# A change to a kernel

A Trainium2 kernel in raw Bass. Each change is traced through the code before it is run; then its result is given, and at the end why.

## The inputs

From the reference program:

~~~python
kernel_name = 'mk_gnn_ffn_d2_gnn_r32_024f51'
~~~

The reference program's inputs, by name, type and shape:

~~~text
x: float32 [3125, 256]
src: int32 [50000]
dst: int32 [50000]
edge_attr_32: float32 [50000, 32]
L0_gnn_We0: float32 [32, 64]
L0_gnn_be0: float32 [64]
L0_gnn_We1: float32 [32, 64]
L0_gnn_be1: float32 [64]
L0_gnn_Wo0: float32 [256]
L0_gnn_bo0: float32 []
L0_gnn_Wo1: float32 [256]
L0_gnn_bo1: float32 []
L0_gnn_Wg0: float32 [256, 256]
L0_gnn_as0: float32 [4, 64]
L0_gnn_ad0: float32 [4, 64]
L0_gnn_Wge0: float32 [64, 256]
L0_gnn_ae0: float32 [4, 64]
L0_gnn_bg0: float32 [256]
L0_gnn_Wg1: float32 [256, 256]
L0_gnn_as1: float32 [1, 256]
L0_gnn_ad1: float32 [1, 256]
L0_gnn_Wge1: float32 [64, 256]
L0_gnn_ae1: float32 [1, 256]
L0_gnn_bg1: float32 [256]
L0_ffn_gate_w: float32 [256, 8]
L0_ffn_gate_b: float32 [8]
L0_ffn_w1: float32 [8, 256, 1024]
L0_ffn_b1: float32 [8, 1024]
L0_ffn_w2: float32 [8, 1024, 256]
L0_ffn_b2: float32 [8, 256]
L1_gnn_lin_w: float32 [1, 256]
L1_gnn_lin_b: float32 [1]
L1_ffn_W_fx: float32 [256, 512]
L1_ffn_b_fx: float32 [512]
L1_ffn_W_x: float32 [256, 512]
L1_ffn_b_x: float32 [512]
L1_ffn_W_slice: float32 [64, 64]
L1_ffn_b_slice: float32 [64]
L1_ffn_W_q: float32 [64, 64]
L1_ffn_W_k: float32 [64, 64]
L1_ffn_W_v: float32 [64, 64]
L1_ffn_W_out: float32 [512, 256]
L1_ffn_b_out: float32 [256]
L1_ffn_temperature: float32 [1, 8, 1, 1]
~~~

## The kernel

This version passes the check below. Parts that the changes do not touch are left out, as marked.

~~~python
from contextlib import ExitStack
import concourse.bass as bass
from concourse import mybir
P = 128
N, E, D = 3125, 50000, 256
NB = -(-N // P)
NP = NB * P
RING = 14
ET = -(-(-(-E // P)) // RING) * RING
EP = ET * P
SPLIT = 9
ED, PH = 32, 64
HEADS = (4, 1)
SW = 8
ROW = 260
# ... lines 16 to 20 left out
SH, SD, SG = 8, 64, 64
ALU = mybir.AluOpType
ACT = mybir.ActivationFunctionType
AX = mybir.AxisListType.X
F32, I32, F16, BF16 = mybir.dt.float32, mybir.dt.int32, mybir.dt.float16, mybir.dt.bfloat16
def after(count):
    return count + 1
class Linked:
    def __init__(self, eng, sem, base=0):
        self.eng, self.sem, self.base, self.n = eng, sem, base, 0
    def __call__(self, instruction):
        self.n += 1
        instruction.then_inc(self.sem, 1)
        self.eng.wait_ge(self.sem, after(self.base + self.n))
class Space:
    def __init__(self, nc, ctx, tag):
        self.nc, self.ctx, self.tag, self.sems, self.from_zero = nc, ctx, tag, [], []
# ... lines 38 to 40 left out
    def block(self):
        self.arm()
        self.nc.all_engine_barrier()
        return self.nc.Block()
    def arm(self):
        for sem in self.sems:
            self.nc.gpsimd.sem_inc(sem, 1)
    def sb(self, name, shape, dt=F32):
        return self.ctx.enter_context(self.nc.sbuf_tensor(f"{self.tag}_{name}", shape, dt))
    def ps(self, name, shape=(P, 512), dt=F32):
        return self.ctx.enter_context(self.nc.psum_tensor(f"{self.tag}_{name}", list(shape), dt))
    def sem(self, name):
        self.sems.append(self.nc.alloc_semaphore(f"{self.tag}_{name}"))
        return self.sems[-1]
    def pool_sem(self, name):
        self.from_zero.append(self.nc.alloc_semaphore(f"{self.tag}_{name}"))
        return self.from_zero[-1]
# ... lines 58 to 60 left out
def across(row, width):
    return row.rearrange("(a n) -> a n", a=1).to_broadcast([P, width])
def constants(nc, g):
    with ExitStack() as ctx:
# ... lines 65 to 67 left out
        with s.block() as block:
            @block.gpsimd
            def _(pool):
                link = Linked(pool, made)
                link(pool.memset(g.ident[:, :], 0.0))
                link(pool.affine_select(out=g.ident[:, :], in_=g.ident[:, :], compare_op=ALU.not_equal,
                                        fill=1.0, base=0, pattern=[[-1, P]], channel_multiplier=1))
                for tri, base in ((g.tri_upto, 0), (g.tri_below, -1)):
                    link(pool.memset(tri[:, :], 1.0))
                    link(pool.affine_select(out=tri[:, :], in_=tri[:, :], compare_op=ALU.is_ge, fill=0.0,
                                            base=base, pattern=[[1, P]], channel_multiplier=-1))
                link(pool.iota(g.count[:, :], pattern=[[1, P]], base=0, channel_multiplier=0,
                               allow_small_or_imprecise_dtypes=True))
            @block.vector
            def _(dve):
                nc.vector.memset(g.ones[:, :], 1.0)
                nc.vector.memset(zero[:, :], 0.0).then_inc(filled, 1)
            @block.sync
            def _(sp):
                sp.wait_ge(filled, after(1))
                sp.dma_start(g.edge_fill.rearrange("(p j) c -> p (j c)", p=P)[:, 0:2048], zero[:, :]).then_inc(filled, 16)
                sp.dma_start(g.edge_fill.rearrange("(p j) c -> p (j c)", p=P)[:, 2048:ET * SW],
                             zero[:, 0:ET * SW - 2048]).then_inc(filled, 16)
                per = NE * SLOTS * D // P // 2048
                for k in range(per):
                    sp.dma_start(g.expert_in.rearrange("(p j) c -> p (j c)", p=P)[:, k * 2048:(k + 1) * 2048],
                                 zero[:, :]).then_inc(filled, 16)
                sp.wait_ge(filled, after(1 + 16 * (2 + per)))
def graph_tables(nc, g, io):
    with ExitStack() as ctx:
        s = Space(nc, ctx, "grf")
        GRP = 8
        dst_i = s.sb("dst_i", [P, ET], I32)
        digit = s.sb("digit", [P, ET], I32)
        low, high = s.sb("low", [P, ET], F16), s.sb("high", [P, ET], F16)
        count16 = s.sb("count16", [P, P], F16)
        oh_low = s.sb("oh_low", [P, 2 * GRP, P], F16)
        oh_high = s.sb("oh_high", [P, 2 * GRP, NB], F16)
        zero16 = s.sb("zero16", [P, P], F16)
        total, upto = s.sb("total", [P, NB]), s.sb("upto", [P, NB])
        t0, t1 = s.sb("t0", [P, NB]), s.sb("t1", [P, NB])
        hist, prefix = s.ps("hist"), s.ps("prefix")
# ... lines 110 to 115 stand in the diff
                group(2 * m + 1, 1)
            assert ET // GRP % 2
            group(ET // GRP - 1, 0)
        with s.block() as block:
            @block.sync
# ... lines 121 to 126 stand in the diff
                dve.wait_ge(loaded, after(32))
                link(nc.vector.memset(zero16[:, :], 0.0))
                link(nc.vector.tensor_copy(count16[:, :], g.count[:, :]))
                link(nc.vector.tensor_copy(g.dst_f[:, :], dst_i[:, :]))
                link(nc.vector.tensor_scalar(digit[:, :], dst_i[:, :], P - 1, None, ALU.bitwise_and))
                link(nc.vector.tensor_copy(low[:, :], digit[:, :]))
# ... lines 133 to 138 stand in the diff
                        oh_low[:, half * GRP:(half + 1) * GRP, :], count16[:, :].unsqueeze(1).to_broadcast([P, GRP, P]),
                        low[:, bass.ds(n * GRP, GRP)].unsqueeze(2).to_broadcast([P, GRP, P]), ALU.is_equal)
                    nc.vector.tensor_tensor(
                        oh_high[:, half * GRP:(half + 1) * GRP, :],
                        count16[:, 0:NB].unsqueeze(1).to_broadcast([P, GRP, NB]),
                        high[:, bass.ds(n * GRP, GRP)].unsqueeze(2).to_broadcast([P, GRP, NB]),
                        ALU.is_equal).then_inc(hot, 1)
# ... lines 146 to 148 left out
                dve.wait_ge(summed, after(1))
# ... lines 150 to 174 left out
            def _(act):
                act.wait_ge(table, after(1))
                nc.scalar.activation(t1[:, :], t1[:, :], ACT.Sqrt).then_inc(rooted, 1)
            @block.tensor
            def _(pe):
                pe.wait_ge(hot, after(1))
                nc.tensor.matmul(hist[:, 0:NB], zero16[:, :], oh_high[:, 0, :], start=True, stop=False,
                                 skip_group_check=True)
                def group(n, half):
                    pe.wait_ge(hot, after(n + 1))
# ... lines 185 to 187 left out
                    mm.then_inc(used, 1)
                by_halves(pe, group)
                nc.tensor.matmul(hist[:, 0:NB], zero16[:, :], oh_high[:, 0, :], start=False, stop=True,
                                 skip_group_check=True).then_inc(counted, 1)
                pe.wait_ge(have, after(1))
                nc.tensor.matmul(prefix[:, 0:NB], g.tri_below[:, :], g.indeg[:, :], start=True, stop=True)
                nc.tensor.matmul(prefix[:, 64:64 + NB], g.ones[:, :], g.indeg[:, :], start=True,
                                 stop=True).then_inc(summed, 1)
# ... lines 196 to 201 left out
ROWS_PART = 5
def load_rows(eng, x, rows, came):
    for c, sem in enumerate(came):
        part = slice(c * ROWS_PART, (c + 1) * ROWS_PART)
        eng.dma_start(x[:, part, :], rows.rearrange("(b p) d -> p b d", p=P)[:, part, :]).then_inc(sem, 16)
def rows_sems(s):
    return [s.sem(f"rows{c}") for c in range(NB // ROWS_PART)]
class Norm:
# ... lines 210 to 212 left out
        self.root, self.half, self.rstd = (s.sb(n, [P, NB]) for n in ("root", "half", "rstd"))
        self.varied, self.rooted = s.sem("varied"), s.sem("rooted")
    def on_vector(self, dve, sem, x, came=()):
        for b in range(NB):
            if came and b % ROWS_PART == 0:
                dve.wait_ge(came[b // ROWS_PART], after(16))
            dve.bn_stats(self.stats[:, b, :], x[:, b, :]).then_inc(sem, 1)
        dve.wait_ge(sem, after(NB))
        link = Linked(dve, sem, NB)
# ... lines 222 to 229 left out
    def block(self, dve, out, x, b):
        return dve.tensor_scalar(out, at(x, b), at(self.mean, b), at(self.rstd, b), ALU.subtract, ALU.mult)
# ... lines 232 to 249 left out
def project_nodes(nc, g, io, layer, x_in, normalise):
    H = HEADS[layer]
    F = D // H
    W = D + 2 * H + 1
    with ExitStack() as ctx:
# ... lines 255 to 259 left out
        prod = s.sb("prod", [P, D])
# ... lines 261 to 263 left out
        full = [s.sb(f"row{i}", [P, ROW]) for i in range(2)]
        row = [r[:, 0:H * (F + 1)].rearrange("p (h f) -> p h f", h=H) for r in full]
        sums = s.sb("sums", [P, NB, 2 * H + 1])
        norm = Norm(s) if normalise else None
        turned = [s.ps(f"turned{i}") for i in range(2)]
        prod_ps = [s.ps(f"prod_ps{i}") for i in range(2)]
        rows_came = rows_sems(s)
        wts, linked, link2, wready = (s.sem(n) for n in ("wts", "linked", "link2", "wready"))
# ... lines 272 to 278 stand in the diff
            def _(sp):
                load_rows(sp, x, x_in, rows_came)
                sp.dma_start(w[:, :, 0:D], nm("Wg").rearrange("(p k) n -> p k n", p=P)).then_inc(wts, 16)
                sp.dma_start(wo[:, :], nm("Wo").rearrange("(p k) -> p k", p=P)).then_inc(wts, 16)
                sp.dma_start(a_row[:, 0, :], across(nm("as").rearrange("h f -> (h f)"), D)).then_inc(wts, 16)
                sp.dma_start(a_row[:, 1, :], across(nm("ad").rearrange("h f -> (h f)"), D)).then_inc(wts, 16)
                sp.dma_start(bo[:, :], across(nm("bo"), 1)).then_inc(wts, 16)
                def body(blocks):
                    for b, i, j in blocks:
                        sp.wait_ge(m_read[i], after(j + 1))
# ... lines 289 to 296 stand in the diff
                        sp.wait_ge(kept[i], after(16 * turns))
            @block.vector
            def _(dve):
                if normalise:
                    norm.on_vector(dve, linked, x, rows_came)
                dve.wait_ge(wts, after(80))
                link = Linked(dve, link2)
                for k in range(2):
                    for c in range(2):
                        link(dve.tensor_tensor(prod[:, :], w[:, k, 0:D], a_row[:, c, :], ALU.mult))
                        link(dve.tensor_reduce(w[:, k, D + c * H:D + (c + 1) * H],
                                               prod[:, :].rearrange("p (h f) -> p h f", h=H), AX, ALU.add))
# ... lines 309 to 337 left out
                dve.tensor_copy(g.node_d[:, :, 0:H], sums[:, :, H:2 * H]).then_inc(summed, 1)
            @block.scalar
            def _(act):
                if normalise:
                    norm.on_scalar(act)
                def body(blocks):
                    for b, i, j in blocks:
# ... lines 345 to 348 left out
                        if normalise:
                            act.wait_ge(fed[i], after(j + 1))
                            act.dma_start(g.x_norm[bass.ds(b * P, P), :], xs[i][:, :]).then_inc(kept[i], 16)
                pairs(act, body)
                act.wait_ge(summed, after(1))
                act.activation(g.small_sb[:, :, 4], sums[:, :, 2 * H], ACT.Exp, bias=bo[:, 0:1]).then_inc(tabled, 1)
# ... lines 355 to 374 left out
def edge_terms(s, g, io, banks):
    WIDE = 512
    TURN = 2 * WIDE
    HT = sum(HEADS)
    room, used = g.counts[:, :, :].rearrange("p b n -> p (b n)").bitcast(F32), [0]
    def part(width, rows=P):
        used[0] += width
        return room[0:rows, used[0] - width:used[0]]
# ... lines 383 to 388 left out
    wts, linked, ready = (s.sem(n) for n in ("e_wts", "e_linked", "e_ready"))
    came, stored = ([s.sem(f"e_{n}{i}") for i in range(2)] for n in ("came", "stored"))
# ... lines 391 to 393 left out
    def on_sync(sp):
        for n in range(2):
# ... lines 396 to 399 left out
            sp.dma_start(ae[lo:hi, :], io[f"L0_gnn_ae{n}"].rearrange("h f -> (h f)").rearrange(
                "(a n) -> a n", a=1).to_broadcast([PH, D])).then_inc(wts, 16)
        def load(t, i):
            sp.dma_start(ea[i], io["edge_attr"][:, bass.ds(t * TURN, TURN)]).then_inc(came[i], 16)
        def turn(t, i, load_more):
# ... lines 405 to 408 left out
            sp.dma_start(g.edge_terms[:, bass.ds(t * TURN, TURN)], terms[i]).then_inc(stored[i], 16)
# ... lines 410 to 418 left out
    def on_vector(dve):
        link = Linked(dve, linked)
# ... lines 421 to 428 left out
        def turn(t, i, m):
            dve.wait_ge(stored[i], after(16 * m))
            for k in range(2):
                dve.wait_ge(downed, after(2 * t + k + 1))
                dve.tensor_copy(terms[i][:, k * WIDE:(k + 1) * WIDE], down[k][0:HT, :]).then_inc(copied, 1)
# ... lines 434 to 443 left out
    def on_tensor(pe):
        pe.wait_ge(ready, after(1))
        def hidden(t, i, nth, k, first=False):
            if k == 0:
                pe.wait_ge(came[i], after(16 * nth))
# ... lines 449 to 462 left out
        with pe.Fori(0, turns // 2) as m:
            turn(2 * m + 1, 1, m + 1)
            turn(2 * m + 2, 0, m + 2)
        for k in range(2):
            outcome(turns - 1, k)
        pe.wait_ge(copied, after(2 * turns))
    def over(eng):
# ... lines 470 to 511 stand in the diff
        BANK = 512
        banks = [(c, min(BANK, NP - c)) for c in range(0, NP, BANK)]
        n_act = (len(banks) + 1) // 2
        n_dve = len(banks) // 2
        DEPTH = 3
        HALF = NP // 2
        src_f = s.sb("src_f", [P, ET])
        number = s.sb("number", [P, NP], F16)
        oh_src = s.sb("oh_src", [P, DEPTH, NP], F16)
        oh_dst = s.sb("oh_dst", [P, DEPTH, P], F16)
        count16 = s.sb("count16", [P, P], F16)
        zero16 = s.sb("zero16", [P, P], F16)
# ... lines 524 to 530 stand in the diff
                @block.sync
                def _(sp):
                    edges["sync"](sp)
            @block.gpsimd
# ... lines 535 to 541 stand in the diff
            @block.vector
            def _(dve):
                if edges:
                    edges["vector"](dve)
                link = Linked(dve, linked)
                link(dve.memset(zero16[:, :], 0.0))
                link(dve.tensor_copy(count16[:, :], g.count[:, :]))
                link(dve.tensor_scalar(src_f[:, :], g.src_i[:, :], float(-HALF), None, ALU.add))
                dve.sem_inc(ready, 1)
                dve.wait_ge(numbered, after(1))
# ... lines 552 to 554 left out
                def step(t, b):
                    dve.wait_ge(used, after(t + b))
                    dve.tensor_scalar(at(oh_dst, (t + b) % DEPTH), count16[:, :], at(g.dst_f, t), at(g.minus_base, b),
                                      ALU.subtract, ALU.is_equal)
                    dve.tensor_scalar(at(oh_src, (t + b) % DEPTH), number[:, :], at(src_f, t), None,
                                      ALU.is_equal).then_inc(hot, 1)
                def block_sums(b, more):
# ... lines 562 to 567 left out
                    dve.wait_ge(summed, after(b + 1))
                    for n, (c, width) in enumerate(banks):
                        if n % 2:
                            dve.tensor_copy(g.counts[:, bass.ds(b, 1), c:c + width].rearrange("p a f -> p (a f)"),
                                            acc[n][:, 0:width]).then_inc(dve_read, 1)
# ... lines 573 to 582 left out
            def _(act):
                if edges:
                    edges["scalar"](act)
                    act.sem_inc(act_read, n_act)
                    edges["over"](act)
                with act.Fori(lo, hi) as b:
                    act.wait_ge(summed, after(b + 1))
                    for n, (c, width) in enumerate(banks):
                        if n % 2 == 0:
                            act.activation(g.counts[:, bass.ds(b, 1), c:c + width].rearrange("p a f -> p (a f)"),
                                           acc[n][:, 0:width], ACT.Copy).then_inc(act_read, 1)
            @block.tensor
            def _(pe):
                if edges:
                    edges["tensor"](pe)
                    pe.sem_inc(used, DEPTH - 1)
                pe.wait_ge(ready, after(1))
                with pe.Fori(lo, hi) as b:
                    first, last = bounds(pe, b)
                    for n, (c, width) in enumerate(banks):
# ... lines 603 to 606 left out
                        pe.matmul(acc[n][:, 0:1], zero16[:, 0:P], zero16[:, 0:1], start=True, stop=False,
                                  skip_group_check=True)
                    with pe.Fori(first, last + 1) as t:
                        pe.wait_ge(hot, after(t + b + 1))
# ... lines 611 to 614 left out
                        mm.then_inc(used, 1)
                    for n, (c, width) in enumerate(banks):
                        mm = pe.matmul(acc[n][:, 0:1], zero16[:, 0:P], zero16[:, 0:1], start=False, stop=True,
                                       skip_group_check=True)
                    mm.then_inc(summed, 1)
def edge_weights(nc, g, io, layer):
    H = HEADS[layer]
    first_head = sum(HEADS[:layer])
    chunks = [(c, min(P, ET - c)) for c in range(0, ET, P)]
    with ExitStack() as ctx:
# ... lines 625 to 628 left out
        before, here, tail = dsts[:, 0:ET], dsts[:, ET:], dsts[:, :].bitcast(F32)
        same, fresh = s.sb("same", [P, ET]), s.sb("fresh", [P, ET])
        rows = s.sb("rows", [P, 4, 2 * H])
# ... lines 632 to 638 left out
        loaded, linked = s.sem("loaded"), s.sem("linked")
        summed_up, transposed, chained, returned = (s.sem(n) for n in ("summed_up", "transposed", "chained", "returned"))
        scanned, stored, node_done, spread = (s.sem(n) for n in ("scanned", "stored", "node_done", "spread"))
        gathered, scattered = s.pool_sem("gathered"), s.pool_sem("scattered")
# ... lines 643 to 649 left out
        with s.block() as block:
            @block.sync
            def _(sp):
                sp.dma_start(before, io["dst_after"][0:EP].rearrange("(p j) -> p j", p=P)).then_inc(loaded, 16)
                sp.dma_start(here, io["dst_after"][1:EP + 1].rearrange("(p j) -> p j", p=P)).then_inc(loaded, 16)
# ... lines 655 to 659 left out
                sp.dma_start(pe_all[:, :, :], g.edge_fill.rearrange("(p j) c -> p j c", p=P)).then_inc(spread, 16)
# ... lines 661 to 664 left out
                for i, (c, n) in enumerate(chunks):
                    sp.dma_start(by_tile[i], w_dram.rearrange("(t c) -> t c", t=ET)[c:c + n, :]).then_inc(w_loaded[i], 16)
            @block.gpsimd
            def _(pool):
                pool.wait_ge(stored, after(16))
                for b in range(NB):
                    pool.indirect_dma_start(
                        out=ends[:, b, :], out_offset=None, in_=g.edge_scan,
                        in_offset=bass.IndirectOffsetOnAxis(ap=g.seg_end[:, b:b + 1], axis=0)).then_inc(gathered, 16)
                pool.wait_ge(node_done, after(1))
                for b in range(NB):
                    pool.indirect_dma_start(
                        out=g.edge_fill, out_offset=bass.IndirectOffsetOnAxis(ap=g.seg_start[:, b:b + 1], axis=0),
                        in_=fill[:, b, :], in_offset=None, bounds_check=EP - 1, oob_is_err=False).then_inc(scattered, 16)
            @block.vector
            def _(dve):
# ... lines 681 to 739 left out
                dve.wait_ge(spread, after(16))
# ... lines 741 to 756 left out
            def _(act):
                act.wait_ge(weighed, after(1))
                act.activation(g.w_self[:, :, 0:H], self_v[:, :, :], ACT.Exp).then_inc(exp_done, 1)
                act.wait_ge(weighed, after(2))
                act.activation(v[:, :].rearrange("p (j h) -> p h j", h=H), uh, ACT.Exp).then_inc(exp_done, 1)
# ... lines 762 to 781 left out
def aggregate(nc, g, io, layer, out_dram):
    H = HEADS[layer]
    F = D // H
    R = H * (F + 1)
    with ExitStack() as ctx:
        s = Space(nc, ctx, f"agg{layer}")
        ring = g.ring
        now = [s.sb(f"now{i}", [P, RING], I32) for i in range(2)]
# ... lines 790 to 798 left out
        came = [s.pool_sem(f"came{k}") for k in range(RING)]
        picked, gate, in_order, freed, summed, read, loaded, finished, stored, consts, linked = (
            s.sem(n) for n in ("picked", "gate", "in_order", "freed", "summed", "read", "loaded", "finished", "stored",
                               "consts", "linked"))
        weighed, apart, numbered = s.sem("weighed"), s.sem("apart"), s.sem("numbered")
        hot, used = ([s.sem(f"{n}{k}") for k in range(2)] for n in ("hot", "used"))
# ... lines 805 to 810 left out
        with s.block() as block:
            @block.gpsimd
            def _(pool):
                with pool.Fori(0, ET // (2 * RING)) as j:
                    for i in range(2):
# ... lines 816 to 818 left out
                        for q in range(RING // 2):
                            pool.wait_ge(freed, after((2 * j + i) * (RING // 2) + q + 1))
                            pool.sem_inc(gate, 1)
                            for k in (2 * q, 2 * q + 1):
                                pool.indirect_dma_start(
                                    out=ring[:, k, :], out_offset=None, in_=g.hx_rows,
                                    in_offset=bass.IndirectOffsetOnAxis(ap=now[i][:, k:k + 1], axis=0)
                                ).then_inc(came[k], 16)
            @block.sync
            def _(sp):
                with sp.Fori(0, ET // RING) as j:
                    for k in range(RING):
                        sp.wait_ge(came[k], 16 * (j + 1))
                        sp.sem_inc(in_order, 1)
# ... lines 833 to 874 left out
            def _(dve):
# ... lines 876 to 890 left out
                def sum_block(b, more):
# ... lines 892 to 901 left out
                    base = res[:, 0, :]
# ... lines 903 to 959 left out
        logits, hot, number, work, before = (cube(n) for n in ("logits", "hot", "number", "work", "before"))
# ... lines 961 to 966 left out
        loaded, linked, link2, numbered, shifted, expd, hotted, cumulated, placed = (
            s.sem(n) for n in ("loaded", "linked", "link2", "numbered", "shifted", "expd", "hotted", "cumulated",
                               "placed"))
# ... lines 970 to 972 left out
        flat = lambda c: c[:, :, :].rearrange("p b e -> p (b e)")
        with s.block() as block:
            @block.sync
            def _(sp):
                load_rows(sp, x, g.x_gnn, rows_came)
                sp.dma_start(gw[:, :, :], io["L0_ffn_gate_w"].rearrange("(p k) e -> p k e", p=P)).then_inc(loaded, 16)
                sp.dma_start(gb[:, :], across(io["L0_ffn_gate_b"], NE)).then_inc(loaded, 16)
            @block.gpsimd
            def _(pool):
                pool.iota(number[:, :, :], pattern=[[0, NB], [1, NE]], base=0, channel_multiplier=0,
                          allow_small_or_imprecise_dtypes=True).then_inc(numbered, 1)
                pool.wait_ge(placed, after(1))
                for b in range(NB):
                    pool.indirect_dma_start(
                        out=g.expert_in, out_offset=bass.IndirectOffsetOnAxis(ap=g.slot_in[:, b:b + 1], axis=0),
                        in_=x[:, b, :], in_offset=None, bounds_check=NE * SLOTS - 1, oob_is_err=False).then_inc(sent, 16)
                pool.wait_ge(sent, 16 * NB)
# ... lines 990 to 1082 left out
def experts(nc, g, io):
    KF = FF // P
    Q = SLOTS // P
# ... lines 1086 to 1090 left out
        rows = s.sb("rows", [P, Q, D])
# ... lines 1092 to 1128 left out
            def _(pool):
                with pool.Fori(0, NE) as e:
                    pool.wait_ge(d_read, after(Q * (e + 1)))
                    pool.dma_start(one(out_d, e), y[:, :, :]).then_inc(y_out, 16)
                    pool.wait_ge(y_out, 16 * (e + 1))
                    pool.sem_inc(y_left, 1)
            @block.vector
            def _(dve):
                with dve.Fori(0, NE) as e:
                    dve.wait_ge(b_in, after(16 * (e + 2)))
                    dve.wait_ge(y_left, after(e))
                    for q in range(Q):
                        dve.wait_ge(d_chunk, after(KF * (e + 1)))
                        dve.tensor_tensor(y[:, q, :], down[q][:, 0:D], b2[:, :], ALU.add).then_inc(d_read, 1)
# ... lines 1143 to 1187 left out
def combine(nc, g, io):
    PART = 5
# ... lines 1190 to 1194 left out
        mask = s.sb("mask", [P, PART, D])
        edge = s.sb("edge", [P, 2, PART * D])
        loaded, stored, linked, done, shared, zeroed = (
            s.sem(n) for n in ("loaded", "stored", "linked", "done", "shared", "zeroed"))
# ... lines 1199 to 1228 left out
            def _(act):
                for c in range(parts):
                    act.wait_ge(came_by[c], 16 * PART)
                    for b in range(PART):
                        col = c * PART + b
                        act.activation(y[c % 2][:, b, :], y[c % 2][:, b, :], ACT.Copy,
                                       scale=g.share[:, col:col + 1]).then_inc(shared, 1)
# ... lines 1236 to 1256 left out
        self.h, self.rest = s.sb("h", [P, D]), s.sb("rest", [P, D])
        self.parts = [s.sb(f"parts{i}", [P, 3, D], BF16) for i in range(2)]
        self.dot, self.gate = s.sb("dot", [P, 2]), s.sb("gate", [P, 2])
        self.given, self.linked = s.sem("given"), s.sem("linked")
# ... lines 1261 to 1266 left out
    def on_vector(self, dve, link, i, turn, dis, acc_out, acc_in, came=None):
# ... lines 1268 to 1270 left out
        hi, mid, low = (self.parts[i][:, n, :] for n in range(3))
# ... lines 1272 to 1292 left out
        norm, gate = Norm(s), Gate(s)
# ... lines 1294 to 1324 left out
            def _(act):
                norm.on_scalar(act)
                act.wait_ge(gate.given, after(32))
                pairs(act, lambda blocks: [gate.on_scalar(act, i, j) for b, i, j in blocks])
def hops(nc, g, io):
    CHUNK = 5
    with ExitStack() as ctx:
# ... lines 1332 to 1334 left out
        gate = Gate(s)
# ... lines 1336 to 1339 left out
        kept, saved, came, summed, read = ([s.sem(f"{n}{i}") for i in range(2)] for n in (
            "kept", "saved", "came", "summed", "read"))
        with s.block() as block:
# ... lines 1343 to 1380 left out
            def _(dve):
                dve.wait_ge(gate.given, after(32))
                with dve.Fori(0, HOPS) as k:
                    def body(blocks):
                        for b, i, j in blocks:
# ... lines 1386 to 1395 left out
                            gate.on_vector(dve, link, i, turn, dis, acc[i][:, :], acc[i][:, :],
                                           came=(came[i], after(16 * (turn + 1))))
                    pairs(dve, body)
            @block.scalar
            def _(act):
                act.wait_ge(gate.given, after(32))
                with act.Fori(0, HOPS) as k:
                    pairs(act, lambda blocks: [gate.on_scalar(act, i, k * TURNS[i] + j) for b, i, j in blocks])
            @block.tensor
            def _(pe):
                with pe.Fori(0, HOPS) as k:
                    def body(blocks):
                        for b, i, j in blocks:
                            pe.wait_ge(read[i], after(k * TURNS[i] + j))
                            for t in range(NB):
                                if t % CHUNK == 0:
                                    pe.wait_ge(here[t // CHUNK], 16 * (k + 1))
                                count = g.counts[:, t, bass.ds(b * P, P)]
# ... lines 1414 to 1420 left out
def slice_weights(nc, g, a, io):
    HW = SH * SD
    with ExitStack() as ctx:
# ... lines 1424 to 1431 left out
        loaded, linked, turned, copied, ready, folded = (
            s.sem(n) for n in ("loaded", "linked", "turned", "copied", "ready", "folded"))
        nm = lambda n: io[f"L1_ffn_{n}"]
        with s.block() as block:
            @block.sync
            def _(sp):
                sp.dma_start(a.x[:, :, :], g.x_gcn.rearrange("(b p) d -> p b d", p=P)).then_inc(loaded, 16)
                sp.dma_start(wx[:, :, :], nm("W_x").rearrange("(p k) n -> p k n", p=P)).then_inc(loaded, 16)
                for o in range(2):
                    sp.dma_start(wsl[o * SD:(o + 1) * SD, :], nm("W_slice")).then_inc(loaded, 16)
                with nc.allow_non_contiguous_dma(reason="512 numbers"):
                    sp.dma_start(bx[:, :], nm("b_x").rearrange("(h d) -> d h", h=SH)).then_inc(loaded, 16)
                sp.dma_start(bsl[:, :], across(nm("b_slice"), SG)).then_inc(loaded, 16)
                sp.dma_start(inv_t[:, :], across(nm("temperature").rearrange("a h b c -> (a h b c)"), SH)).then_inc(loaded, 16)
            @block.gpsimd
            def _(pool):
                pool.iota(a.valid[:, :], pattern=[[P, NB]], base=0, channel_multiplier=1,
                          allow_small_or_imprecise_dtypes=True).then_inc(ready, 1)
# ... lines 1450 to 1476 left out
            def _(pe):
# ... lines 1478 to 1486 left out
                for o in range(2):
                    half = slice(o * SD, (o + 1) * SD)
# ... lines 1489 to 1493 left out
def slice_tokens(nc, g, a, io):
    HW = SH * SG
    with ExitStack() as ctx:
# ... lines 1497 to 1506 left out
        bn, linked, summed, zeroed = s.sem("bn"), s.sem("linked"), s.sem("summed"), s.sem("zeroed")
        fed, t_done, t_copied, m_done, m_read, shifted, expd, soft, tok_done = (
# ... lines 1509 to 1513 left out
        with s.block() as block:
            @block.vector
            def _(dve):
# ... lines 1517 to 1524 left out
                def step(block, following):
# ... lines 1526 to 1536 left out
                    dve.wait_ge(expd[i], after(j + 1))
# ... lines 1538 to 1543 left out
                dve.wait_ge(summed, after(1))
# ... lines 1545 to 1547 left out
            def _(act):
# ... lines 1549 to 1554 left out
                def step(block, following):
                    b, i, j = block
                    act.wait_ge(shifted[i], after(j + 1))
                    act.activation(sw[i][:, :], sw[i][:, :], ACT.Exp).then_inc(expd[i], 1)
# ... lines 1559 to 1565 left out
            def _(pe):
# ... lines 1567 to 1598 left out
                mm.then_inc(summed, 1)
def slice_attention(nc, g, a, io):
    with ExitStack() as ctx:
# ... lines 1602 to 1612 left out
        loaded, linked, vec, ten, expd = (s.sem(n) for n in ("loaded", "linked", "vec", "ten", "expd"))
# ... lines 1614 to 1616 left out
        with s.block() as block:
            @block.sync
            def _(sp):
                sp.dma_start(wfx[:, :, :], nm("W_fx").rearrange("(k p) n -> p k n", p=P)).then_inc(loaded, 16)
                sp.dma_start(bfx[:, :], nm("b_fx").rearrange("(a n) -> a n", a=1)).then_inc(loaded, 16)
                for w, n in ((wq, "W_q"), (wk, "W_k"), (wv, "W_v")):
                    sp.dma_start(w[:, :], nm(n)).then_inc(loaded, 16)
                sp.dma_start(wo[:, :, :], nm("W_out").rearrange("(h c) d -> c h d", h=SH)).then_inc(loaded, 16)
            @block.vector
            def _(dve):
# ... lines 1627 to 1651 left out
                dve.wait_ge(expd, after(1))
# ... lines 1653 to 1667 left out
            def _(act):
                act.wait_ge(vec, after(5))
                act.activation(fl(at_), fl(at_), ACT.Exp, scale=float(SD) ** -0.5).then_inc(expd, 1)
# ... lines 1671 to 1705 left out
def slice_output(nc, g, a, io, out):
    with ExitStack() as ctx:
        s = Space(nc, ctx, "out")
        now = [s.sb(f"now{i}", [P, SH * SG]) for i in range(2)]
# ... lines 1710 to 1712 left out
        loaded, linked = s.sem("loaded"), s.sem("linked")
        copied, done, made, stored = ([s.sem(f"{n}{i}") for i in range(2)] for n in ("copied", "done", "made", "stored"))
        with s.block() as block:
            @block.sync
            def _(sp):
                sp.dma_start(bias[:, :], across(io["L1_ffn_b_out"], D)).then_inc(loaded, 16)
                def body(blocks):
                    for b, i, j in blocks:
                        sp.wait_ge(made[i], after(j + 1))
                        sp.dma_start(out[bass.ds(b * P, P), :], y[i][:, :]).then_inc(stored[i], 16)
                pairs(sp, body)
                for i in range(2):
                    sp.wait_ge(stored[i], after(16 * TURNS[i]))
            @block.scalar
            def _(act):
                def body(blocks):
                    for b, i, j in blocks:
                        act.wait_ge(done[i], after(j))
                        act.activation(now[i][:, :], at(a.swt, b), ACT.Copy).then_inc(copied[i], 1)
                pairs(act, body)
            @block.tensor
            def _(pe):
                def body(blocks):
                    for b, i, j in blocks:
                        pe.wait_ge(copied[i], after(j + 1))
                        pe.wait_ge(made[i], after(j))
                        for m in range(4):
                            mm = pe.matmul(acc[i][:, 0:D], now[i][:, m * P:(m + 1) * P], a.v2[:, m, :], start=(m == 0),
                                           stop=(m == 3))
                        mm.then_inc(done[i], 1)
                pairs(pe, body)
            @block.vector
            def _(dve):
                dve.wait_ge(loaded, after(16))
                def body(blocks):
                    for b, i, j in blocks:
                        link = Linked(dve, linked, b)
                        dve.wait_ge(done[i], after(j + 1))
                        dve.wait_ge(stored[i], after(16 * j))
                        link(dve.tensor_tensor(y[i][:, :], acc[i][:, 0:D], bias[:, :], ALU.add))
                        dve.tensor_tensor(y[i][:, :], y[i][:, :], at(a.x, b), ALU.add).then_inc(made[i], 1)
                pairs(dve, body)
def main_program(nc, io, out):
    with ExitStack() as whole:
        g = Space(nc, whole, "all")
        dram = lambda name, shape, dt=F32: nc.dram_tensor(name, shape, dt, kind="Internal").ap()
# ... lines 1759 to 1765 stand in the diff
        g.hop_parts = dram("hop_parts", [2 * NP, 3 * D], BF16)
        g.ident, g.count, g.ones = g.sb("ident", [P, P]), g.sb("count", [P, P]), g.sb("ones", [P, P])
        g.tri_upto, g.tri_below = g.sb("tri_upto", [P, P]), g.sb("tri_below", [P, P])
        g.dis, g.share = g.sb("dis", [P, NB]), g.sb("share", [P, NB])
        g.slot_in, g.slot_out = g.sb("slot_in", [P, NB], I32), g.sb("slot_out", [P, NB], I32)
        constants(nc, g)
        with ExitStack() as counted:
            g.counts = counted.enter_context(nc.sbuf_tensor("counts", [P, NB, NP], F16))
            with ExitStack() as graph:
                sb = lambda n, shape, dt=F32: graph.enter_context(nc.sbuf_tensor(n, shape, dt))
                g.src_i, g.dst_f = sb("src_i", [P, ET], I32), sb("dst_f", [P, ET])
                g.indeg, g.inv_deg, g.has, g.minus_base = (sb(n, [P, NB]) for n in ("indeg", "inv_deg", "has", "minus_base"))
                g.seg_start, g.seg_end = sb("seg_start", [P, NB], I32), sb("seg_end", [P, NB], I32)
                g.tiles, g.tile_pairs = sb("tiles", [P, NB + 1], I32), sb("tile_pairs", [P, NB + 1], I32)
                g.small_sb = sb("small_sb", [P, NB, SW])
# ... lines 1781 to 1783 left out
                c_space = Space(nc, graph, "count")
                c_sems = [c_space.sem(n) for n in ("hot", "used", "summed", "act_read", "dve_read")]
                c_space.arm()
                for layer, target in enumerate((g.x_mid, g.x_gnn)):
                    if layer:
                        project_nodes(nc, g, io, layer, g.x_mid, False)
                    with ExitStack() as held:
# ... lines 1791 to 1800 stand in the diff
            route(nc, g, io)
            experts(nc, g, io)
            combine(nc, g, io)
            hops_start(nc, g, io)
            hops(nc, g, io)
        with ExitStack() as slices:
            a = Space(nc, slices, "slc")
# ... lines 1808 to 1814 left out
def kernel(**inputs):
    import numpy as np
    import concourse.bacc as bacc
    from concourse.bass_utils import run_bass_kernel_spmd
    a = {k: np.ascontiguousarray(v) for k, v in inputs.items()}
    pad = lambda v, n, fill=0: np.concatenate([v, np.full((n - len(v), *v.shape[1:]), fill, v.dtype)])
    x, src, dst, ea = a.pop("x"), a.pop("src"), a.pop("dst"), a.pop("edge_attr_32")
    src, dst, ea = pad(src, EP, NP - 1), pad(dst, EP, NP - 1), pad(ea, EP)
# ... lines 1823 to 1829 stand in the diff
    }
    arrays = {"in_" + k: np.ascontiguousarray(v).reshape(v.shape or (1,)) for k, v in arrays.items()}
    nc = bacc.Bacc("TRN2", target_bir_lowering=False, num_devices=1)
    io = {k[3:]: nc.dram_tensor(k, v.shape, mybir.dt.from_np(v.dtype), kind="ExternalInput").ap()
          for k, v in arrays.items()}
    out = nc.dram_tensor("out_0_dram", (NP, D), F32, kind="ExternalOutput").ap()
# ... lines 1836 to 1838 left out
~~~

## The check

Each version is built for the chip and then run in the instruction-level simulator with its race detector on. The run must end, and the outputs must be finite and agree with the reference within bounds. A version can fail by a data race, a semaphore race, a deadlock, NaN or inf, wrong values, a read of memory that it has not written, or a refusal by the build. The simulator fills memory that was never written with NaN and refuses most reads of bytes that still belong to an earlier tile.

## Change 1, to the kernel above

~~~diff
--- before.py
+++ after.py
@@ -110,6 +110,9 @@
         loaded, linked, hot, used = s.sem("loaded"), s.sem("linked"), s.sem("hot"), s.sem("used")
         counted, summed, table, rooted = s.sem("counted"), s.sem("summed"), s.sem("table"), s.sem("rooted")
         have = s.sem("have")
+        src_rows, src_turned = s.sb("src_rows", [P, ET], I32), s.sb("src_turned", [P, ET], I32)
+        src_low, src_high = s.sb("src_low", [P, ET], F16), s.sb("src_high", [P, ET], F16)
+        src_came, src_split, src_kept = s.sem("src_came"), s.sem("src_split"), s.sem("src_kept")
         def by_halves(eng, group):
             with eng.Fori(0, ET // GRP // 2) as m:
                 group(2 * m, 0)
@@ -121,6 +124,13 @@
             def _(sp):
                 sp.dma_start(dst_i[:, :], io["dst_cols"]).then_inc(loaded, 16)
                 sp.dma_start(g.src_i[:, :], io["src_cols"]).then_inc(loaded, 16)
+                sp.dma_start(src_rows[:, :], io["src_rows"]).then_inc(src_came, 16)
+                sp.dma_start(src_turned[:, :], io["src_turned"].rearrange("(p j) -> p j", p=P)).then_inc(src_came, 16)
+                sp.wait_ge(src_split, after(1))
+                sp.dma_start(g.src_low.rearrange("(p j) -> p j", p=P), src_low[:, :]).then_inc(src_kept, 16)
+                sp.wait_ge(src_split, after(2))
+                sp.dma_start(g.src_high.rearrange("(p j) -> p j", p=P), src_high[:, :]).then_inc(src_kept, 16)
+                sp.wait_ge(src_kept, after(32))
             @block.vector
             def _(dve):
                 link = Linked(dve, linked)
@@ -133,6 +143,13 @@
                 link(nc.vector.tensor_scalar(digit[:, :], dst_i[:, :], 7, None, ALU.logical_shift_right))
                 link(nc.vector.tensor_copy(high[:, :], digit[:, :]))
                 nc.vector.memset(zero16[:, 0:1], 0.0).then_inc(used, 1)
+                dve.wait_ge(src_came, after(32))
+                link(nc.vector.tensor_scalar(src_turned[:, :], src_turned[:, :], P - 1, None, ALU.bitwise_and))
+                link(nc.vector.tensor_copy(src_low[:, :], src_turned[:, :]))
+                dve.sem_inc(src_split, 1)
+                link(nc.vector.tensor_scalar(src_rows[:, :], src_rows[:, :], 7, None, ALU.logical_shift_right))
+                link(nc.vector.tensor_copy(src_high[:, :], src_rows[:, :]))
+                dve.sem_inc(src_split, 1)
                 def group(n, half):
                     dve.wait_ge(used, after(n))
                     nc.vector.tensor_tensor(
@@ -272,7 +289,7 @@
         fed, t_done, t_copied, m_done, m_read, stored, kept = (
             [s.sem(f"{n}{i}") for i in range(2)]
             for n in ("fed", "t_done", "t_copied", "m_done", "m_read", "stored", "kept"))
-        summed, expd, tabled, out_done = (s.sem(n) for n in ("summed", "expd", "tabled", "out_done"))
+        summed, tabled = (s.sem(n) for n in ("summed", "tabled"))
         nm = lambda n: io[f"L0_gnn_{n}{layer}"]
         with s.block() as block:
             @block.sync
@@ -289,8 +306,6 @@
                         sp.dma_start(g.hx_rows[bass.ds(b * P, P), :], full[i][:, :]).then_inc(stored[i], 16)
                 pairs(sp, body)
                 sp.wait_ge(tabled, after(1))
-                sp.dma_start(g.small.rearrange("(b p) c -> p b c", p=P), g.small_sb[:, :, :]).then_inc(out_done, 16)
-                sp.wait_ge(out_done, after(16))
                 for i, turns in ((0, -(-NB // 2)), (1, NB // 2)):
                     sp.wait_ge(stored[i], after(16 * turns))
                     if normalise:
@@ -470,42 +485,111 @@
         for i in range(2):
             eng.wait_ge(stored[i], after(16 * (turns // 2 + 1 - i)))
     return {"sync": on_sync, "vector": on_vector, "scalar": on_scalar, "tensor": on_tensor, "over": over}
-def gather_small(s, g, io):
-    half = RING // 2
-    ring = s.sb("ring", [P, RING, SW])
-    ids = g.ids
-    now = [s.sb(f"now{i}", [P, half], I32) for i in range(2)]
-    came = [s.pool_sem(f"came{k}") for k in range(RING)]
-    listed = s.pool_sem("listed")
-    picked, taken, gate = (s.sem(n) for n in ("picked", "taken", "gate"))
-    def on_pool(pool):
-        def issue(j, i):
-            pool.tensor_copy(now[i][:, :], ids[:, bass.ds(j * RING + i * half, half)]).then_inc(picked, 1)
-            pool.wait_ge(picked, after(2 * j + i + 1))
-            pool.sem_inc(gate, 1)
-            for k in range(half):
-                pool.indirect_dma_start(
-                    out=ring[:, i * half + k, :], out_offset=None, in_=g.small,
-                    in_offset=bass.IndirectOffsetOnAxis(ap=now[i][:, k:k + 1], axis=0)
-                ).then_inc(came[i * half + k], 16)
-        def take(j, i):
-            for k in range(half):
-                pool.wait_ge(came[i * half + k], 16 * (j + 1))
-            pool.tensor_copy(g.per_edge[:, bass.ds(j * RING + i * half, half), :],
-                             ring[:, i * half:(i + 1) * half, :]).then_inc(taken, 1)
-            pool.wait_ge(taken, after(2 * j + i + 1))
-        pool.dma_start(ids[:, :], io["src_rows"]).then_inc(listed, 16)
-        pool.wait_ge(listed, 16)
-        issue(0, 0)
-        issue(0, 1)
-        with pool.Fori(1, ET // RING) as j:
-            for i in range(2):
-                take(j - 1, i)
-                issue(j, i)
-        take(ET // RING - 1, 0)
-        take(ET // RING - 1, 1)
-    return on_pool
-def counts_and_gather(nc, g, io, c_sems, blocks, first_part):
+def lookup(nc, g, layer):
+    H = HEADS[layer]
+    V = H + 1
+    WIDE = V * NB
+    GRP = (4, 7)[layer]
+    CHUNK = 28
+    CHUNKS = ET // CHUNK
+    PER = CHUNK // GRP
+    BANKS = 6
+    assert ET % CHUNK == 0 and CHUNK % GRP == 0 and GRP * WIDE <= 512
+    with ExitStack() as ctx:
+        s = Space(nc, ctx, f"look{layer}")
+        room, used = g.counts[:, SPLIT:, :].rearrange("p b n -> p (b n)"), [0]
+        def part(width):
+            used[0] += width
+            return room[:, used[0] - width:used[0]]
+        low = [part(CHUNK * P) for i in range(3)]
+        hot = [part(CHUNK * P) for i in range(2)]
+        mask = part(ET * NB).rearrange("p (j b) -> p j b", b=NB)
+        high = part(ET)
+        prod = [part(2 * GRP * WIDE).bitcast(F32) for i in range(2)]
+        lane = s.sb("lane", [P, 1])
+        pieces = s.sb("pieces", [P, 3, WIDE], BF16)
+        value, rest = s.sb("value", [P, V, NB]), s.sb("rest", [P, V, NB])
+        bank = [s.ps(f"bank{i}") for i in range(BANKS)]
+        numbered, linked, tabled, masked, hotted, looked, multed, picked = (
+            s.sem(n) for n in ("numbered", "linked", "tabled", "masked", "hotted", "looked", "multed", "picked"))
+        came, high_came = [s.sem(f"came{i}") for i in range(3)], s.sem("high_came")
+        flat = lambda t: t[:, :, :].rearrange("p v b -> p (v b)")
+        out = g.per_edge[:, :, 0:V] if H == 4 else g.per_edge[:, :, 0:8:4]
+        with s.block() as block:
+            @block.sync
+            def _(sp):
+                sp.dma_start(high, g.src_high.rearrange("(p j) -> p j", p=P)).then_inc(high_came, 16)
+                for c in range(CHUNKS):
+                    if c >= 3:
+                        sp.wait_ge(hotted, after(c - 2))
+                    sp.dma_start(low[c % 3], across(g.src_low[c * CHUNK * P:(c + 1) * CHUNK * P], CHUNK * P)
+                                 ).then_inc(came[c % 3], 16)
+            @block.gpsimd
+            def _(pool):
+                pool.iota(lane[:, :], pattern=[[0, 1]], base=0, channel_multiplier=1,
+                          allow_small_or_imprecise_dtypes=True).then_inc(numbered, 1)
+                pool.memset(g.per_edge[:, :, :], 0.0).then_inc(numbered, 1)
+            @block.vector
+            def _(dve):
+                link = Linked(dve, linked)
+                link(dve.tensor_copy(value[:, 0:H, :], g.small_sb[:, :, 0:H].rearrange("p b h -> p h b")))
+                link(dve.tensor_copy(value[:, H, :], g.small_sb[:, :, 4]))
+                link(dve.tensor_copy(pieces[:, 0, :], flat(value)))
+                link(dve.tensor_tensor(flat(rest), flat(value), pieces[:, 0, :], ALU.subtract))
+                link(dve.tensor_copy(pieces[:, 1, :], flat(rest)))
+                dve.tensor_tensor(pieces[:, 2, :], flat(rest), pieces[:, 1, :], ALU.subtract).then_inc(tabled, 1)
+                dve.wait_ge(numbered, after(2))
+                def spread(c):
+                    dve.wait_ge(came[c % 3], after(16 * (c // 3 + 1)))
+                    if c >= 2:
+                        dve.wait_ge(looked, after((c - 1) * PER))
+                    dve.tensor_scalar(hot[c % 2], low[c % 3], lane[:, 0:1], None, ALU.is_equal).then_inc(hotted, 1)
+                    rows = slice(c * CHUNK, (c + 1) * CHUNK)
+                    dve.tensor_tensor(mask[:, rows, :], g.count[:, 0:NB].unsqueeze(1).to_broadcast([P, CHUNK, NB]),
+                                      high[:, rows].unsqueeze(2).to_broadcast([P, CHUNK, NB]),
+                                      ALU.is_equal).then_inc(masked, 1)
+                def pick(n):
+                    dve.wait_ge(multed, after(n + 1))
+                    dve.tensor_reduce(out[:, n * GRP:(n + 1) * GRP, :],
+                                      prod[n % 2].rearrange("p (j v b) -> p j v b", j=GRP, v=V), AX,
+                                      ALU.add).then_inc(picked, 1)
+                dve.wait_ge(high_came, after(16))
+                spread(0)
+                spread(1)
+                for n in range(ET // GRP):
+                    c = n // PER
+                    if n % PER == 0 and n:
+                        if c + 1 < CHUNKS:
+                            spread(c + 1)
+                    dve.wait_ge(looked, after(n + 1))
+                    dve.wait_ge(masked, after(c + 1))
+                    if n >= 2:
+                        dve.wait_ge(picked, after(n - 1))
+                    dve.tensor_tensor(prod[n % 2].rearrange("p (j v b) -> p j v b", j=GRP, v=V),
+                                      bank[n % BANKS][:, 0:GRP * WIDE].rearrange("p (j v b) -> p j v b", j=GRP, v=V),
+                                      mask[:, n * GRP:(n + 1) * GRP, :].unsqueeze(2).to_broadcast([P, GRP, V, NB]),
+                                      ALU.mult).then_inc(multed, 1)
+                    if n:
+                        pick(n - 1)
+                pick(ET // GRP - 1)
+                dve.wait_ge(picked, after(ET // GRP))
+            @block.tensor
+            def _(pe):
+                pe.wait_ge(tabled, after(1))
+                for n in range(ET // GRP):
+                    c = n // PER
+                    if n % PER == 0:
+                        pe.wait_ge(hotted, after(c + 1))
+                    if n >= BANKS:
+                        pe.wait_ge(multed, after(n - BANKS + 1))
+                    for k in range(GRP):
+                        j = n * GRP + k - c * CHUNK
+                        for piece in range(3):
+                            mm = pe.matmul(bank[n % BANKS][:, k * WIDE:(k + 1) * WIDE], hot[c % 2][:, j * P:(j + 1) * P],
+                                           pieces[:, piece, :], start=(piece == 0), stop=(piece == 2),
+                                           skip_group_check=True)
+                    mm.then_inc(looked, 1)
+def counts_part(nc, g, io, c_sems, blocks, first_part):
     lo, hi = blocks
     with ExitStack() as ctx:
         s = Space(nc, ctx, f"cnt{lo}")
@@ -524,7 +608,6 @@
         acc = [s.ps(f"acc{i}") for i in range(len(banks))]
         numbered, linked, ready, diag = (s.sem(n) for n in ("numbered", "linked", "ready", "diag"))
         hot, used, summed, act_read, dve_read = c_sems
-        gather_on_pool = gather_small(s, g, io)
         edges = edge_terms(s, g, io, acc) if first_part else None
         with s.block() as block:
             if edges:
@@ -535,7 +618,6 @@
             def _(pool):
                 pool.iota(number[:, :], pattern=[[1, NP]], base=-HALF, channel_multiplier=0,
                           allow_small_or_imprecise_dtypes=True).then_inc(numbered, 1)
-                gather_on_pool(pool)
             def bounds(eng, b):
                 return (eng.value_load(g.tiles[0:1, bass.ds(b, 1)], min_val=0, max_val=ET - 1),
                         eng.value_load(g.tiles[0:1, bass.ds(b + 1, 1)], min_val=0, max_val=ET - 1))
@@ -1759,7 +1841,7 @@
         g.edge_fill, g.edge_scan = dram("edge_fill", [EP, SW]), dram("edge_scan", [EP, SW])
         g.edge_w = dram("edge_w", [EP * 4])
         g.edge_terms = dram("edge_terms", [sum(HEADS), EP])
-        g.hx_rows, g.small = dram("hx_rows", [NP, ROW]), dram("small", [NP, SW])
+        g.hx_rows, g.src_low, g.src_high = dram("hx_rows", [NP, ROW]), dram("src_low", [EP], F16), dram("src_high", [EP], F16)
         g.expert_in, g.expert_out = dram("expert_in", [NE * SLOTS, D]), dram("expert_out", [NE * SLOTS, D])
         g.x_norm, g.x_mid, g.x_gnn, g.x_moe, g.x_gcn = (
             dram(n, [NP, D]) for n in ("x_norm", "x_mid", "x_gnn", "x_moe", "x_gcn"))
@@ -1791,10 +1873,10 @@
                         words = max(ET * (SW + 1), ET * SW + 2 * NB * SW, RING * ROW)
                         room = held.enter_context(nc.sbuf_tensor(f"room{layer}", [P, words], F32))
                         g.per_edge = room[:, 0:ET * SW].rearrange("p (j c) -> p j c", c=SW)
-                        g.ids = room[:, ET * SW:ET * (SW + 1)].bitcast(I32)
                         g.spare = room[:, ET * SW:ET * SW + 2 * NB * SW].rearrange("p (n b c) -> p n b c", n=2, c=SW)
                         g.ring = room[:, 0:RING * ROW].rearrange("p (k c) -> p k c", c=ROW)
-                        counts_and_gather(nc, g, io, c_sems, ((0, SPLIT), (SPLIT, NB))[layer], layer == 0)
+                        lookup(nc, g, layer)
+                        counts_part(nc, g, io, c_sems, ((0, SPLIT), (SPLIT, NB))[layer], layer == 0)
                         g.w_cols = held.enter_context(nc.sbuf_tensor(f"w_cols{layer}", [P, ET, 4], F32))
                         edge_weights(nc, g, io, layer)
                         aggregate(nc, g, io, layer, target)
@@ -1823,7 +1905,7 @@
     arrays = {
         "x": pad(x, NP),
         "src_cols": src.reshape(ET, P).T, "dst_cols": dst.reshape(ET, P).T,
-        "src_rows": src.reshape(P, ET),
+        "src_rows": src.reshape(P, ET), "src_turned": src.reshape(P, ET).T.reshape(EP),
         "dst_after": np.concatenate([np.full(1, -1, dst.dtype), dst]),
         "edge_attr": ea.T,
         **a,
~~~

### Trace

1. Hunks in order.
 - `graph_tables` gains four tiles, three semaphores, two loads, four linked DVE operations and two stores to DRAM `g.src_low` and `g.src_high`.
 - `project_nodes` drops `expd`, `out_done` and the store of `g.small`.
 - `gather_small` is replaced by `lookup`, which has six PSUM tiles, scratch in `g.counts[:, SPLIT:, :]`, small SBUF tiles and twelve semaphores. `counts_part` loses the Pool gather.
 - DRAM `small` becomes `src_low` and `src_high`. `g.ids` goes. `lookup` is called before `counts_part`. The host adds `src_turned`.

2. Constants: NB = 25, NP = 3200, ET = 392, EP = 50176. CHUNK 28 gives 14 chunks. Layer 0 has V = 5, WIDE = 125, GRP = 4, PER = 7 and 98 groups. Layer 1 has V = 2, WIDE = 50, GRP = 7, PER = 4 and 56 groups. GRP*WIDE is 500 or 350, so the assert holds and one group fits one 512-word bank.

3. `graph_tables` loads: two DMAs raise `src_came` by 32 in all, and `dve.wait_ge(src_came, after(32))` expects 33 with the arming 1. Only the full total satisfies it, so sharing one semaphore is sound. Each in-place mask or shift is linked before its copy reads it. `dve.sem_inc(src_split, 1)` follows a link wait on the copy, so the count means that the copy has completed. The first store reads `src_low` after count 2, the second reads `src_high` after count 3. `sp.wait_ge(src_kept, after(32))` holds SP until both DRAM writes have landed. `zero16[:, 0:1]` had already released `used`; PE waits for `hot`, which simply comes later. No cycle arises.

4. Layout: `src.reshape(P, ET).T.reshape(EP)` puts edge (p, j) at j*128+p. Load and store both use `(p j)`, so the flat order survives. `src_rows` puts edge (p, j) at p*392+j, and `high` is read back as `(p j)`. Values up to 127 and 24 are exact in F16. Node 3199 splits into 24 and 127, inside both one-hot ranges.

5. Scratch size in F16 elements: low 3*3584 = 10752, hot 7168, mask 9800, high 392, prod 2*1000 = 2000. The sum is 30112 of 16*3200 = 51200. `prod` starts at element 28112 of a region beginning at 28800; both are even, so the F32 view is 4-byte aligned. Could it destroy counts? Layer 0 fills blocks 0 to 8 after its lookup, and layer 1's lookup touches only 9 to 24 before `(SPLIT, NB)` is counted. `edge_terms` makes its own use of `g.counts` later, in another block of layer 0. That closes the overlap.

6. SP ring of three: `if c >= 3: sp.wait_ge(hotted, after(c - 2))`. At c = 3 one completed `spread` is needed, the reader of slot 0. At c = 13, eleven are needed, so spread(10), which read slot 1, has ended. `spread(c)` waits 16*(c//3+1)+1 on its own slot semaphore. The next DMA on a slot is issued only after the previous one was awaited and read, so no two DMAs mix on one semaphore. DVE awaits every one up to c = 13.

7. Hot ring of two: `dve.wait_ge(looked, after((c - 1) * PER))`. For c = 2 in layer 0 that is seven groups, all of chunk 0. It is called at n = 7, when DVE has already waited for group 6. For c = 13, called at n = 84, 84 groups are needed, those of chunks 0 to 11. PE at chunk c waits for c+1 on `hotted`; that spread was issued one chunk earlier. At n = 0 both spread(0) and spread(1) exist. Does this deadlock? PE at n = 6 needs one multiplication, which needs only group 0. PE at n = 97 needs 92 multiplications, and mult(91) needs only group 91. No cycle forms.

8. PSUM: PE writes bank n%6 after `multed` shows n-5 multiplications, so mult(n-6), the bank's previous reader, is complete. DVE reads bank n%6 only after `looked` n+1. PE by then works on a different bank until mult(n) retires. The increment sits on the last matmul, and the Trainium skill's TensorE page says matmuls complete in program order. No bank is accessed by both engines at once.

9. Accumulation: each k runs pieces 0, 1, 2 with start on 0. The PSUM page of the Trainium skill says a `first_mm` clears bits over the whole bank, not data. Column slice k is finished before slice k+1 starts, so the clear harms nothing. All GRP*WIDE columns are written before DVE reads them.

10. `prod` ring: mult(n) waits for n-1 picks, so pick(n-2), reader of the same slot, is done. pick(n-1) waits for n multiplications. At the end pick(97) waits for 98 and the last wait covers 98 picks. `masked` c+1 covers spread(c); spread(c+1) writes other rows. The count rises in order on one engine.

11. Values: out[p, (v b)] is the sum over q of hot[q, p]*piece[q, v, b], that is, value v of node b*128+low. The mask selects b = high and the reduce sums over b. Three BF16 pieces keep about 24 bits. Could a non-finite value of an unselected node spoil it through 0*inf? `pad(x, NP)` gives zero rows, and unselected nodes carry the same tables whose full columns are already computed. The layer 1 pad rows come from `aggregate`, whose finishing lines are left out; nothing printed makes them non-finite.

12. Layer 1 output: `0:8:4` selects channels 0 and 4, matching `small_sb` 0:H and 4. The Pool memset of all `per_edge` precedes the picks through `numbered` after(2). `lane` is covered too.

13. `small_sb`: the Exp write signals `tabled`, which SP still awaits. It follows `summed` from DVE. `lookup` begins with a barrier, so removing the DMA leaves the DVE read ordered. The channel 0:H writer is in left-out lines, but the removed DMA read it at the same point.

14. Operand legality: F16 stationary with BF16 moving are both 2-byte operands, and the passing `hops` uses F16 `counts` and BF16 `parts`, though its matmul line is left out. `mult` reads one PSUM tensor and one SBUF tensor, with three free dimensions each, which fits the three-dimension pattern. The F32 pointer scalar with an F16 stream is legal on VectorE. All operands start at partition 0. Pool touches only SBUF.

15. Space: `graph_tables` grows by 2*1568+2*784 = 4704 bytes, roughly 185 KB in all, counts of 160000 included. `lookup` adds about 1.8 KB beside the 14560-byte room. Six PSUM banks fit in eight. `ring` and `now` left `counts_part`, so it shrinks.

16. Removed names: `expd`, `out_done`, `g.small` and `g.ids` appear in no printed remaining line of their scope. `aggregate` overlays `ring` on the old `ids` bytes, so it cannot have relied on them. Left-out lines cannot be checked. The fifteen Pool semaphores of the gather disappear together with every one of their waits.

17. Nothing found fails. The riskiest new access is PE's rewrite of `hot[c % 2]`'s source while matmuls may still read it; `dve.wait_ge(looked, after((c - 1) * PER))` closes it. The residual risk lies in left-out uses of dropped names and in the builder's view of mixed operands. The forecast is a pass.

Verdict before the run: it passes the check (chance of passing: 80 in 100).

### Result

The version passed the check. It also gave the right result on a Trainium2 chip.

## Why change 1 passed

A near version read memory that it had not written, or went out of bounds:

~~~text
RuntimeError: Attempt to read data for sbuf tensor room1 (id: 116) accessed memory that's potentially conflicting with
  - prj1_x (line 49, 
~~~

From that version to this one:

~~~diff
--- before.py
+++ after.py
@@ -529,4 +529,5 @@
                 pool.iota(lane[:, :], pattern=[[0, 1]], base=0, channel_multiplier=1,
                           allow_small_or_imprecise_dtypes=True).then_inc(numbered, 1)
+                pool.memset(g.per_edge[:, :, :], 0.0).then_inc(numbered, 1)
             @block.vector
             def _(dve):
@@ -538,5 +539,5 @@
                 link(dve.tensor_copy(pieces[:, 1, :], flat(rest)))
                 dve.tensor_tensor(pieces[:, 2, :], flat(rest), pieces[:, 1, :], ALU.subtract).then_inc(tabled, 1)
-                dve.wait_ge(numbered, after(1))
+                dve.wait_ge(numbered, after(2))
                 def spread(c):
                     dve.wait_ge(came[c % 3], after(16 * (c // 3 + 1)))
~~~

The easiest place to break was `g.per_edge`, a view of the fresh `room1` tensor. The removed gather filled all `SW` = 8 channels of each edge: its copy wrote `g.per_edge[:, bass.ds(j * RING + i * half, half), :]`. `lookup` writes through `out`: channels 0 to 4 in layer 0, and only 0 and 4 in layer 1 (`0:8:4`), which leaves six of eight unwritten.

The near version lacked `pool.memset(g.per_edge[:, :, :], 0.0)`. Its message names a read of `room1` that meets bytes of `prj1_x`, a tensor of the earlier layer 1 projection. Likely a later reader takes whole channel rows or a span across the gaps; the message names no instruction, and the reader is in left-out lines.

The memset claims every channel of all 392 rows. `dve.wait_ge(numbered, after(2))` needs both Pool increments on top of the arming 1, so the memset has finished before any `pick` writes real sums and cannot zero them later. The rule, that most reads of an earlier tile's bytes are refused before the new tile writes them, comes from the check and the message. The rings are ordered as well: DVE rewrites `hot[c % 2]` only after `dve.wait_ge(looked, after((c - 1) * PER))`. The chip run confirms the values.

The trace in hindsight. The forecast was right. Steps 6 to 10 decide the rings and banks, and their counts recompute. Step 12 holds the key line, "The Pool memset of all `per_edge` precedes the picks", but gives only its order, not that the replaced gather wrote eight channels where layer 1 now writes two.

Step 17 is false: "PE's rewrite of `hot[c % 2]`'s source". PE only reads `hot`; DVE writes it with `tensor_scalar`. The access that failed in the near version is the read of `room1`, which step 17 does not rank.

Steps 11, 13, 14 and 16 rested partly on left-out lines; the result settles their doubts about finite pad rows, the `small_sb` writer, mixed F16 and BF16 operands, and dropped names. No second fault was named.

To carry over. When a copy that filled whole rows of a reused buffer is replaced by writes to some channels, list the channels left unwritten and check that a fill covers them and is awaited before the partial writes.
